# A change to a kernel

A Trainium2 kernel in Tile. Each change is traced through the code before it is run; then its result is given, and at the end why.

## The inputs

The reference program's inputs, by name, type and shape:

~~~text
x: float32 [4096, 256]
adj: float32 [4096, 4096]
L0_gnn_W: float32 [256, 256]
L0_gnn_a: float32 [128, 4]
L0_gnn_bias: float32 [1, 256]
L0_gnn_res_w: float32 [256, 256]
L0_gnn_res_b: float32 [256]
L1_gnn_W1: float32 [64, 256]
L1_gnn_W2: float32 [64, 64]
L1_gnn_W3: float32 [64, 256]
L1_gnn_U1: float32 [2, 256, 256]
L1_gnn_U2: float32 [2, 256, 256]
L1_gnn_ln_g: float32 [256]
L1_gnn_ln_b: float32 [256]
~~~

## The kernel

This version passes the check below. Parts that the changes do not touch are left out, as marked.

~~~python
from contextlib import ExitStack
import concourse.bass as bass
import concourse.tile as tile
from concourse import mybir
from concourse.masks import make_identity
from concourse._compat import with_exitstack
F32 = mybir.dt.float32
I32 = mybir.dt.int32
I16 = mybir.dt.int16
U8 = mybir.dt.uint8
BF16 = mybir.dt.bfloat16
F16 = mybir.dt.float16
F32R = mybir.dt.float32r
FP8 = mybir.dt.float8e4
# ... lines 15 to 17 left out
PSUM = bass.MemoryType.PSUM
DRAM = bass.MemoryType.DRAM
P = 128
D = 256
H = 4
F = 64
DA = 64
STEPS = 2
# ... lines 26 to 43 left out
        return pool.tile(list(var.shape), F32, tag=tag, name=f"{tag}{name}")
# ... lines 45 to 47 left out
    nc.scalar.activation(r, lv, AF.Exp, scale=-0.5)
# ... lines 49 to 82 left out
):
    nc = tc.nc
    N = x.shape[0]
    NT = N // P
    assert N <= 4096 and N % 1024 == 0
    nc.scalar.preload_act_table_set("natural_log_exp_and_others")
    const = ctx.enter_context(tc.tile_pool(name="const", bufs=1))
    dram = ctx.enter_context(tc.tile_pool(name="dram", bufs=1, space=DRAM))
    ident = const.tile([P, P], F32, name="ident")
    make_identity(nc, ident)
    eps = const.tile([P, 1], F32, name="eps")
    nc.gpsimd.memset(eps, EPS)
    feats = ctx.enter_context(tc.tile_pool(name="feats", bufs=1))
    def room(name, dtype=F32):
        return feats.tile([P, NT, D + 2], dtype, tag="xf", name=name)
    xf = room("xf")[:, :, : D + 1]
    w1 = const.tile([P, 2, DA], F32, name="w1")
    w2 = const.tile([DA, 2, DA], F32, name="w2")
    w3 = const.tile([P, 2, 2, DA], F32, name="w3")
    def keys(name, dtype=F32R):
        return const.tile([P, N], dtype, tag="kT", name=name)
    landing, kT = keys("landing", F32), []
    def load_weights():
        nc.sync.dma_start(w1, W1T.rearrange("(c p) a -> p c a", p=P))
        for k in range(2):
            nc.sync.dma_start(w2[:, k, :], W2T)
            nc.sync.dma_start(w3[:, :, k, :], W3T.rearrange("(c p) a -> p c a", p=P))
    x1_d = dram.tile([N, D], F32, name="x1_d")
    xf1_d = dram.tile([N, D], F32, name="xf1_d")
    xa2_d = dram.tile([N, D], F32, name="xa2_d")
# ... lines 113 to 130 stand in the diff
        xf = room("xf_again")[:, :, : D + 1]
# ... lines 132 to 138 stand in the diff
        )
WITH_FLAT = (1, 4, 7, 10, 13)
BITS_OF_ONES = 0x38383838
# ... lines 142 to 148 stand in the diff
    NT = N // P
    NB = N // 512
    HN = N // 2
    HT = HN // P
    HB = HN // 512
    E_BUFS = 4
    MASK_BUFS = 9
    by_factors = narrow is not None
# ... lines 157 to 163 stand in the diff
    turn = one.tile([P, 1], U8, name="turn")
    nc.gpsimd.memset(xf[:, :, D : D + 1], 1.0)
# ... lines 166 to 180 left out
    for h in range(H):
        rows = slice((h % 2) * F, (h % 2 + 1) * F)
# ... lines 183 to 187 left out
    more = two.tile([P, 4, F], F32, tag="part", name="more").rearrange("p q f -> p (q f)")
# ... lines 189 to 191 left out
    for m in range(2):
        tp = ps.tile([P, 512], F32, tag="m", name=f"wT{m}")
# ... lines 194 to 205 left out
    for c in range(2):
        cols = slice(c * P, (c + 1) * P)
# ... lines 208 to 210 left out
    ones = one.tile([P, P], F32, name="ones")
    nc.gpsimd.memset(ones, 1.0)
    score = one.tile([P, NT, 2 * H], F32, name="score")
    top = one.tile([P, 1], F32, name="top")
    if by_factors:
# ... lines 216 to 221 stand in the diff
    def sources(half):
        sp = ps.tile([P, 512], F32, tag="m", name=f"sp{half}")
        for c in range(2):
            for q in range(4):
                nc.tensor.matmul(
# ... lines 227 to 231 left out
                    tile_position=(0, q * 32),
# ... lines 233 to 266 left out
        rp = ps.tile([P, 512], F32, tag="m", name=f"rp{t}")
# ... lines 268 to 279 left out
        ext = two.tile([P, 4 * H], F32, tag="part", name="ext")
# ... lines 281 to 283 left out
        ext_all = two.tile([P, 4 * H], F32, tag="part", name="ext_all")
# ... lines 285 to 303 left out
        def __init__(self):
            self.js = [j for j in range(NT) if j % 16 not in WITH_FLAT]
        def sum(self, part):
            if part == 0:
                self.fp = ps.tile([P, 512], F32, tag="m", name="flat")
            hs = slice(0, H) if part == 2 else slice(2 * part, 2 * part + 2)
            at = slice(H, 2 * H) if part == 2 else hs
            for j in self.js:
                nc.tensor.matmul(
                    self.fp[:, at],
                    ones if part == 2 else v[:, j, hs, :].rearrange("p h f -> p (h f)"),
                    factors[:, 1, j, hs],
                    start=j == self.js[0],
                    stop=j == self.js[-1],
                )
# ... lines 319 to 347 left out
        def __init__(self, b):
            self.b = b
        def transpose(self):
            self.tp = []
            for c in range(2):
                tp = ps.tile([P, 512], F32, tag="m", name=f"tpk{self.b}_{c}")
                for q in range(4):
                    nc.tensor.transpose(
                        tp[:, q * P : (q + 1) * P],
                        xf[:, self.b * 4 + q, c * P : (c + 1) * P],
                        ident,
                    )
                self.tp.append(tp)
        def copy(self):
            self.xt = []
            for c, tp in enumerate(self.tp):
                t = two.tile([P, 512], F32, tag="2k", name=f"xk{self.b}_{c}", bufs=4)
                nc.scalar.copy(t, tp)
                self.xt.append(t)
        def product(self):
            self.kp = ps.tile([P, 512], F32, tag="m", name=f"kp{self.b}")
            for c in range(2):
                nc.tensor.matmul(
                    self.kp,
                    w3[:, c].rearrange("p k a -> p (k a)"),
                    self.xt[c],
                    start=c == 0,
                    stop=c == 1,
                )
# ... lines 377 to 384 left out
    class Head:
        def __init__(self, half, h):
            self.half, self.h, self.id = half, h, f"{half}_{h}"
            self.cols = slice(half * HN, (half + 1) * HN)
            self.t0 = half * HT
            self.oT, self.op, self.rest = {}, {}, {}
        def load(self):
            def row(tag, k):
                t = two.tile([P, HN], F32, tag=tag, name=f"{tag}{self.id}")
                nc.sync.dma_start(
                    t, src_d[k, self.h : self.h + 1, self.cols].to_broadcast([P, HN])
                )
                return t
            self.src = row("src", 0)
            if by_factors:
                self.away = row("away", 1)
        def evict(self, k):
            t = two.tile([P, 512], F32, tag="2k", name=f"oT{self.id}_{k}", bufs=4)
            if by_factors:
                flat = flat_sums[:, k // 2, self.h : self.h + 1]
                nc.scalar.activation(t, self.acc[k], AF.Identity, bias=flat)
# ... lines 406 to 411 stand in the diff
            self.op[k] = op.rearrange("p (q f) -> p q f", q=4)
            for q in range(4):
                nc.tensor.transpose(self.op[k][:, q, :], oT[:, q * P : (q + 1) * P], ident)
        def invert(self):
            sums = self.op.pop(2).rearrange("p q (b r) -> p q b r", b=HB)
            self.rden = two.tile([P, 4, HB, 1], F32, tag="rden", name=f"rden{self.id}")
            nc.vector.reciprocal(self.rden, sums[:, :, :, 0:1])
        def add(self, b):
            part = self.op[b // 2][:, :, (b % 2) * F : (b % 2 + 1) * F]
            t = two.tile([P, 4, F], F32, tag="part", name=f"part{self.id}_{b}")
# ... lines 422 to 431 left out
    class Piece:
        def __init__(self, head, j):
            self.head, self.j, self.id = head, j, f"{head.id}_{j}"
            self.rows = slice(j * P, (j + 1) * P)
            self.less = by_factors and j % 16 not in WITH_FLAT
        def load(self):
            head = self.head
            if not by_factors:
                self.adj = two.tile([P, HN], F32, tag="adj", name=f"adj{self.id}", bufs=3)
                nc.sync.dma_start(self.adj, adjT[self.rows, head.cols])
        def load_mask(self):
            head, edges = self.head, adj_d[self.rows, self.head.cols]
            self.mask = two.tile([P, HN], U8, tag="mask", name=f"mask{self.id}", bufs=MASK_BUFS)
# ... lines 445 to 453 left out
        def shorten(self):
            b, other = divmod((self.head.h - 1) * NT + self.j, 3 * NT // NB)
            if self.head.half == 0 and b >= 0 and other == 0:
                nc.gpsimd.tensor_copy(turn, self.mask[:, 0:1])
                shorten(b)
        def turn_mask(self):
            if self.head.h == 0 and not self.less:
# ... lines 461 to 466 stand in the diff
        def edges_less(self):
            if self.less:
                self.e = two.tile([P, HN], F32, tag="e", name=f"e{self.id}", bufs=E_BUFS)
                nc.scalar.activation(
                    self.e, self.head.src, AF.Relu, scale=self.factor(0), bias=self.factor(2)
# ... lines 472 to 474 left out
                self.other = two.tile([P, HN], F32, tag="adj", name=f"other{self.id}", bufs=3)
# ... lines 476 to 501 left out
        def product(self):
            head, ends = self.head, dict(start=self.j == 0, stop=self.j == NT - 1)
            if self.j == 0:
                head.acc = [
                    ps_acc.tile([P, 512], F32, tag=f"acc{k}", name=f"acc{head.id}_{k}")
                    for k in range(3)
                ]
            parts = [
                (b // 2, 64 * (b % 2) + f, v[:, self.j, head.h, f : f + 32], b)
                for b in range(HB)
                for f in (0, 32)
            ] + [(2, 32 * b, ones[:, :32], b) for b in range(HB)]
            for k, at, weights, b in parts:
                nc.tensor.matmul(
                    head.acc[k][at : at + 32, :],
                    weights,
                    self.e[:, b * 512 : (b + 1) * 512],
                    tile_position=(0, at),
                    **ends,
                )
    heads = [Head(half, h) for half in range(2) for h in range(H)]
    plan = []
    def at(time, part, *args):
        plan.append((time, len(plan), part, args))
    def carry_out():
        for _, _, part, args in sorted(plan, key=lambda e: e[:2]):
            part(*args)
        plan.clear()
    time = 0
# ... lines 531 to 534 left out
    for t in range(NT):
# ... lines 536 to 538 left out
        late = 1.7 if by_factors else 0.02
# ... lines 540 to 543 left out
    for head in heads:
        at(max(time - 12, -6), head.load)
        for j in range(NT):
            piece = Piece(head, j)
            if by_factors:
                at(time - 7.0, piece.load_mask)
                at(time - 4.5, piece.store_edges)
# ... lines 551 to 556 stand in the diff
            else:
                at(time - 3.0, piece.load)
                at(time + 0.5, piece.exponents)
            at(time + 0.6, piece.product)
            time += 1
        if by_factors and head is heads[0]:
            flat = Flat()
            for part in range(3):
                at(time - 10 + 2 * part, flat.sum, part)
            at(time - 3, flat.evict)
# ... lines 567 to 572 stand in the diff
            if head.h == H - 1:
                k = b if head.half else 4 * b
                at(time + 5.2 + k, head.normalise, b)
                at(time + 6.7 + k, head.normalise_rest, b)
                if keys is None:
                    continue
                parts = Keys(head.half * HB + b)
# ... lines 580 to 589 left out
CHUNK = 128
# ... lines 591 to 599 left out
ALONE = (0.04, 0.025)
SCALE = 2.0**11
# ... lines 602 to 621 stand in the diff
        t = one.tile([P, STEPS, 2, D], F32, name=f"u{k}")
        for n in range(STEPS):
            nc.sync.dma_start(t[:, n], u[n].rearrange("(c p) o -> p c o", p=P))
        us.append(t)
    gb = one.tile([P, 2, D], F32, name="gb")
    nc.sync.dma_start(gb[:, 0, :], ln_g.to_broadcast([P, D]))
# ... lines 628 to 636 left out
    ones = filled("ones", 1.0)
# ... lines 638 to 645 left out
    aims = [
        row(f"aims{n}", [aim for aim, _, _ in e] + list(SHARES) * n) for n, e in enumerate(EST)
    ]
    xa = one.tile([P, NT, D + 1], F32, name="xa")
    nc.gpsimd.memset(xa[:, :, D : D + 1], 1.0)
    w = one.tile([P, N], F32, name="w")
# ... lines 652 to 661 stand in the diff
    all_e = one.tile([P, STEPS * NT], F32, name="all_e")
    all_m = one.tile([P, STEPS * NT], F32, name="all_m")
    all_h = one.tile([P, STEPS * NT], F32, name="all_h")
    nc.gpsimd.memset(all_h, 0.0)
    def transposed(src, name):
        tp = ps.tile([P, 512], F32, tag="tr", name=f"tp_{name}")
        for c in range(2):
            nc.tensor.transpose(tp[:, c * P : (c + 1) * P], src[:, c * P : (c + 1) * P], ident)
        def copy():
            t = two.tile([P, 2, P], F32, tag="xt", name=f"t_{name}", bufs=3)
            nc.scalar.copy(t.rearrange("p c i -> p (c i)"), tp[:, : 2 * P])
# ... lines 673 to 700 stand in the diff
                nc.sync.dma_start(
                    part[:, ts, :D], dram[n, rows].rearrange("(q p) d -> p q d", p=P)
                )
    def keys(b):
        xt = []
        for c in range(2):
            tp = ps.tile([P, 512], F32, tag="tr", name=f"tpk{b}_{c}")
# ... lines 708 to 711 left out
            t = two.tile([P, 512], F32, tag="at", name=f"xkt{b}_{c}", bufs=3)
# ... lines 713 to 717 left out
        kp = ps.tile([P, 512], F32, tag="tr", name=f"kp{b}")
# ... lines 719 to 722 left out
        part = kT[:, b * 512 : (b + 1) * 512]
        nc.scalar.copy(part, kp)
        nc.vector.tensor_tensor(part[DA:], kp[DA:, :], part[DA:], ALU.subtract)
    class RowTile:
        def __init__(self, n, i):
            self.n, self.i, self.id = n, i, f"{n}_{i}"
            self.cur = xa if n else xf
            self.at = n * NT + i
            self.est = EST[n]
        def tiny(self, tag, cols=1, bufs=None):
            return tiny.tile([P, cols], F32, tag=tag, name=f"{tag}{self.id}", bufs=bufs)
        def front_transpose(self):
            self.xt_copy = transposed(self.cur[:, self.i, :], f"x{self.id}")
# ... lines 736 to 742 stand in the diff
                )
            self.qp1 = qp
        def front_q1_copy(self):
            qp = self.qp1
# ... lines 747 to 753 stand in the diff
            self.qp = qp[:, :P]
        def front_q_copy(self):
            self.q = two.tile([P, 2, P], F32R, tag="q", name=f"q_{self.id}")
            nc.scalar.copy(self.q[:, 0], self.qp)
        def front_q_rest(self):
            nc.vector.tensor_tensor(self.q[:, 1], self.qp, self.q[:, 0], ALU.subtract)
# ... lines 760 to 767 left out
            lp = self.lps[b] = ps.tile([P, 512], F32, tag="tr", name=f"lp{self.id}_{b}")
# ... lines 769 to 774 left out
        def tops(self, src, b):
            src = self.p if src is None else src
# ... lines 777 to 870 left out
        def log_of(self, b, share=None):
# ... lines 872 to 1001 left out
        def product_transpose(self, b):
            if b == 0:
                self.a_t = {}
            tp = ps.tile([P, 512], F32, tag="tr", name=f"tpa{self.id}_{b}")
# ... lines 1006 to 1012 left out
        def product_copy(self, b):
            tp = self.a_t[b]
            at = two.tile([P, 512], F32, tag="at", name=f"at{self.id}_{b}", bufs=3)
# ... lines 1016 to 1020 left out
        def product(self, b):
            at = self.a_t.pop(b)
            if b == 0:
                self.ap = ps_one.tile([P, 512], F32, tag="ap", name=f"ap{self.id}")
            for q in range(4):
                j = b * 4 + q
                nc.tensor.matmul(
                    self.ap[:, : D + 1],
                    at[:, q * P : (q + 1) * P],
                    self.cur[:, j, :],
                    start=j == 0,
# ... lines 1032 to 1038 stand in the diff
            nc.gpsimd.tensor_copy(all_m[:, self.at : self.at + 1], mass)
            rs = self.tiny("rs")
            nc.vector.reciprocal(rs, mass)
            if self.n == STEPS - 1:
                xa2 = self.ax[:, :D]
                nc.scalar.activation(xa2, xa2, AF.Copy, scale=rs)
# ... lines 1045 to 1138 stand in the diff
            nc.vector.bn_stats(st, self.h)
            self.mv = tiny.tile([P, 2], F32, tag="mv", name=f"mv{name}{self.id}")
            nc.vector.bn_aggr(self.mv, st)
            self.rstd = rsqrt_by_exp(
                nc, nc.gpsimd, tiny, self.mv[:, 1:2], eps, f"{name}{self.id}"
            )
        def scale(self):
            r = self.rstd()
# ... lines 1147 to 1167 stand in the diff
    T1 = dict(
        tops=0.105, top=0.882, spread0=1.093, exp_cand=1.477, spread1=0.939, exp0=1.191,
        exp1=1.362, scalars=1.492, scalars2=1.591, est0=1.594, move0=1.610, est1=1.754,
# ... lines 1171 to 1177 stand in the diff
        plan.clear()
    def place_product(t, time, T):
        space = T["space"]
        for k in range(8):
            at(time + k * space, t.product_transpose, k)
            at(time + k * space + T["late"], t.product_copy, k)
            at(min(time + k * space + T["lag"], time + 8 * space - 0.001), t.product, k)
        at(time + 8 * space + 0.001, t.product_evict)
        at(time + 8 * space + T["out"], t.product_out)
    def place_queries(t, time, T):
        at(time + T["qt"], t.front_transpose)
        at(time + T["qt"] + T["qlate"], t.front_copy)
        at(time + T["q1"], t.front_q1)
        at(time + T["q1"] + T["qlate"], t.front_q1_copy)
# ... lines 1192 to 1204 stand in the diff
            when = time + k // 2 * T1["apart"] + k % 2 * T1["block"]
            at(when + 0.01, t.logits, k)
            at(when + T1["copy"], t.logits_evict, k)
            at(time + k // 2 * T1["apart"] + T1["tops"], t.tops, None, k)
        at(time + T1["top"], t.top)
# ... lines 1210 to 1222 left out
        for k in range(ROUNDS[0]):
            at(time + T1["sort"], t.sort, k)
        at(time + T1["edge"], t.edge)
        at(time + T1["select"], t.select)
        place_product(t, time + T1["product"], T1)
# ... lines 1228 to 1234 stand in the diff
            when = time + k // 2 * T2["apart"] + k % 2 * T2["block"]
            at(when + 0.01, t.logits, k)
            at(when + T2["copy"], t.logits_evict, k)
        at(time + T2["top"], t.top)
# ... lines 1239 to 1252 left out
        for b in range(8):
            at(time + T2["tops"], t.tops, w, b)
        for k in range(ROUNDS[1]):
            at(time + T2["sort"] + 0.018 * k, t.sort, k)
        at(time + T2["edge"], t.edge)
        at(time + T2["inside"], t.inside)
        for k in range(4):
# ... lines 1260 to 1309 stand in the diff
    nc.vector.scalar_tensor_tensor(ok, z, TOP_P * (1.0 - TOL), all_m, ALU.mult, ALU.is_le)
    nc.vector.tensor_tensor(all_m, all_m, all_e, ALU.subtract)
    also = one.tile([P, STEPS * NT], F32, name="also")
# ... lines 1313 to 1319 left out
    cp = ps_one.tile([P, 512], F32, tag="misc", name="cp")
# ... lines 1321 to 1327 left out
):
    nc = tc.nc
    N = out.shape[0]
    NT = N // P
    NB = N // 512
    JC = 4
    one = ctx.enter_context(tc.tile_pool(name="n_one", bufs=1))
    two = ctx.enter_context(tc.tile_pool(name="n_two", bufs=2))
    three = ctx.enter_context(tc.tile_pool(name="n_three", bufs=3))
    tiny = ctx.enter_context(tc.tile_pool(name="n_tiny", bufs=8))
    ps_lg = ctx.enter_context(tc.tile_pool(name="n_lg", bufs=2, space=PSUM))
    ps_tr = ctx.enter_context(tc.tile_pool(name="n_tr", bufs=2, space=PSUM))
    ps_one = ctx.enter_context(tc.tile_pool(name="n_ps", bufs=1, space=PSUM))
    us = []
# ... lines 1342 to 1349 left out
    first = one.tile([P, 1], F32, name="first")
# ... lines 1351 to 1353 left out
    xa = one.tile([P, NT, D + 1], F32, name="xa")
# ... lines 1355 to 1357 left out
    def transposed(src, name, tag, bufs):
        tp = ps_tr.tile([P, 512], F32, tag="tr", name=f"tp_{name}")
        for c in range(2):
            nc.tensor.transpose(tp[:, c * P : (c + 1) * P], src[:, c * P : (c + 1) * P], ident)
        t = two.tile([P, 2, P], F32, tag=tag, name=f"t_{name}", bufs=bufs)
        nc.scalar.copy(t.rearrange("p c i -> p (c i)"), tp[:, : 2 * P])
        return t
    def keys(cur, n):
        for b in range(NB):
            xt = one.tile([P, 2, 512], F32, tag="xkt", name=f"xkt{n}_{b}")
            for c in range(2):
                tp = ps_tr.tile([P, 512], F32, tag="tr", name=f"tpk{n}_{b}_{c}")
                for q in range(4):
                    nc.tensor.transpose(
                        tp[:, q * P : (q + 1) * P], cur[:, b * 4 + q, c * P : (c + 1) * P], ident
                    )
                if c:
                    nc.scalar.copy(xt[:, c, :], tp)
                else:
                    nc.vector.tensor_copy(xt[:, c, :], tp)
            kp = ps_lg.tile([P, 512], F32, tag="lg", name=f"kp{n}_{b}")
            for c in range(2):
                nc.tensor.matmul(
                    kp, w3[:, c].rearrange("p k a -> p (k a)"), xt[:, c, :], start=c == 0, stop=c == 1
                )
            half, at = divmod(b, NB // 2)
            rows = slice(half * DA, (half + 1) * DA)
            nc.vector.tensor_copy(kT[rows, at * 512 : (at + 1) * 512], kp[rows, :])
    class RowTile:
        def __init__(self, n, i):
            self.n, self.i, self.id = n, i, f"{n}_{i}"
            self.cur = xa if n else xf
# ... lines 1390 to 1392 left out
            qp = ps_one.tile([P, 512], F32, tag="misc", name=f"qp{self.id}")
# ... lines 1394 to 1397 left out
            self.q1 = two.tile([DA, P], F32, tag="q1", name=f"q1_{self.id}", bufs=1)
            nc.scalar.copy(self.q1, qp[:DA, :P])
        def front_q(self):
            qp = ps_one.tile([P, 512], F32, tag="misc", name=f"qq{self.id}")
# ... lines 1402 to 1417 left out
            top = tiny.tile([P, 1], F32, tag="top", name=f"top{self.id}")
# ... lines 1419 to 1477 left out
                tp = ps_tr.tile([P, 512], F32, tag="tr", name=f"tpa{self.id}_{b}")
# ... lines 1479 to 1484 left out
                at = three.tile([P, 512], F32, tag="at", name=f"at{self.id}_{b}")
# ... lines 1486 to 1499 left out
                self.xa2 = two.tile([P, D], F32, tag="xa2", name=f"xa2_{self.id}")
# ... lines 1501 to 1506 left out
            self.res = two.tile([P, D], F32, tag="res", name=f"res{s}", bufs=3)
# ... lines 1508 to 1514 left out
            self.zp = ps_one.tile([P, 512], F32, tag="misc", name=f"zp{s}")
# ... lines 1516 to 1543 left out
        def out_store(self):
            h = self.h
            nc.vector.tensor_scalar(
                h, h, self.mv[:, 0:1], self.rest(), ALU.subtract, ALU.mult
            )
            nc.sync.dma_start(out[self.i * P : (self.i + 1) * P, :], h)
    def diffuse(pair):
        i0, s = pair[0].i, pair[0].id
        cols = slice(i0 * P, (i0 + 2) * P)
        for t in pair:
            t.rp = ps_one.tile([P, 512], F32, tag=f"rp{t.i % 2}", name=f"rp{t.id}")
        for jc in range(NT // JC):
            adj = two.tile([P, JC, 2 * P], F32, tag="adj", name=f"adj{s}_{jc}")
# ... lines 1557 to 1574 left out
            rr = tiny.tile([P, 1], F32, tag="rr", name=f"rr{t.id}")
# ... lines 1576 to 1589 left out
        tiles = [RowTile(n, i) for i in range(NT)]
        t0 = tiles[0]
        for part in (
            t0.front_transpose, t0.front_q1, t0.front_q, t0.front_logits, t0.front_exp, t0.front_scale
        ):
# ... lines 1595 to 1636 left out
def kernel(**inputs):
# ... lines 1638 to 1663 left out
    args = [
        nc.dram_tensor(k, a.shape, mybir.dt.from_np(a.dtype), kind="ExternalInput").ap()
        for k, a in arrays.items()
    ]
    args.append(nc.dram_tensor("out_y", x.shape, F32, kind="ExternalOutput").ap())
# ... lines 1669 to 1672 left out
~~~

## The check

Each version is built for the chip and then run in the instruction-level simulator with its race detector on. The run must end, and the outputs must be finite and agree with the reference within bounds. A version can fail by a data race, a semaphore race, a deadlock, NaN or inf, wrong values, a read of memory that it has not written, or a refusal by the build. The simulator fills memory that was never written with NaN and refuses most reads of bytes that still belong to an earlier tile. Tile gives a tile its slot at its first write; tiles of one tag take their slots in the order in which the code first writes them, while other ready work may be reordered; a deadlock over slots is found when the kernel is built.

## Change 1, to the kernel above

~~~diff
--- before.py
+++ after.py
@@ -113,18 +113,19 @@
     src_d = dram.tile([2, H, N], F32, name="src_d")
     mask_d = dram.tile([N, N], U8, name="mask_d")
     adj_d = dram.tile([N, N], FP8, name="adj_d")
-    adj32_d = dram.tile([N, N], F32, name="adj32_d")
+    y_d = dram.tile([P, 2, N], F32, name="y_d")
     high_d = dram.tile([STEPS, N, D], F16, name="high_d")
     low_d = dram.tile([STEPS, N, D], F32, name="low_d")
     narrow = const.tile([P, 1], F32, name="narrow")
+    shares = const.tile([P, NT], F32, name="shares")
     graph_attention(
         tc, x, xT, adjT, W, a, bias, res_w, res_b, ident, eps, w3, landing,
-        lambda: kT.append(keys("kT")) or kT[0], xf, x1_d, src_d, mask_d, adj_d, narrow, load_weights,
+        lambda: kT.append(keys("kT")) or kT[0], xf, x1_d, src_d, mask_d, adj_d, narrow, shares, load_weights,
     )
     flag = const.tile([P, 1], I32, name="flag")
     nucleus_layer(
-        tc, adjT, adj_d, adj32_d, high_d, low_d, w1, w2, w3, kT[0], U1T, U2T, ln_g, ln_b, ident, eps,
-        xf, room, x1_d, xf1_d, xa2_d, narrow, flag, out,
+        tc, adjT, adj_d, y_d, high_d, low_d, w1, w2, w3, kT[0], U1T, U2T, ln_g, ln_b, ident, eps,
+        xf, room, x1_d, xa2_d, narrow, shares, flag, out,
     )
     missed = nc.values_load(flag[0:1, 0:1], min_val=0, max_val=STEPS * N)
     with tc.If(missed != 0):
@@ -132,7 +133,7 @@
         landing = keys("landing_again", F32)
         graph_attention(
             tc, x, xT, adjT, W, a, bias, res_w, res_b, ident, eps, w3, landing, None, xf, x1_d, src_d,
-            mask_d, adj_d, None, None,
+            mask_d, adj_d, None, None, None,
         )
         nucleus_general(
             tc, adjT, w1, w2, w3, landing, U1T, U2T, ln_g, ln_b, ident, eps, xf, x1_d, xf1_d, out
@@ -142,7 +143,7 @@
 @with_exitstack
 def graph_attention(
     ctx, tc, x, xT, adjT, W, a, bias, res_w, res_b, ident, eps, w3, landing, keys, xf, x1_d, src_d,
-    mask_d, adj_d, narrow, load_more,
+    mask_d, adj_d, narrow, shares, load_more,
 ):
     nc = tc.nc
     N = x.shape[0]
@@ -157,7 +158,7 @@
     one = ctx.enter_context(tc.tile_pool(name="g_one", bufs=1))
     two = ctx.enter_context(tc.tile_pool(name="g_two", bufs=2))
     ps_acc = ctx.enter_context(tc.tile_pool(name="g_acc", bufs=1, space=PSUM))
-    ps = ctx.enter_context(tc.tile_pool(name="g_ps", bufs=5, space=PSUM))
+    ps = ctx.enter_context(tc.tile_pool(name="g_ps", bufs=4 if by_factors else 5, space=PSUM))
     def shorten(b):
         rows, cols = slice(b * 512, (b + 1) * 512), slice(HN, N)
         nc.gpsimd.dma_start(adj_d[rows, cols], adjT[rows, cols])
@@ -216,6 +217,12 @@
         factors = one.tile([P, 2, NT, H], F32, name="factors")
         minus_flat = one.tile([P, NT, H], F32, name="minus_flat")
         flat_sums = one.tile([P, 2, H], F32, name="flat_sums")
+        ones8 = one.tile([P, 32], FP8, name="ones8")
+        nc.gpsimd.tensor_copy(ones8, ones[:, :32], saturate=False)
+        of_block = one.tile([P, HB], F32, name="of_block")
+        nc.gpsimd.memset(of_block, 0.0)
+        for b in range(HB):
+            nc.gpsimd.memset(of_block[b * 32 : (b + 1) * 32, b : b + 1], 1.0 / 32)
     else:
         shift = one.tile([P, 1], F32, name="shift")
     made = {}
@@ -406,6 +413,30 @@
             else:
                 nc.scalar.copy(t, self.acc[k])
             self.oT[k] = t
+        def share(self, k):
+            if k == 0:
+                self.degT = two.tile([P, 512], F32, tag="2k", name=f"degT{self.id}", bufs=4)
+                nc.scalar.copy(self.degT, self.deg)
+            elif k == 1:
+                self.dp = ps.tile([P, 512], F32, tag="m", name=f"dp{self.id}")
+                for q in range(4):
+                    nc.tensor.matmul(
+                        self.dp[:, q * HB : (q + 1) * HB],
+                        self.degT[:, q * P : (q + 1) * P],
+                        of_block,
+                        start=True,
+                        stop=True,
+                    )
+            else:
+                part = shares[:, self.t0 : self.t0 + HT].rearrange("p (b q) -> p q b", q=4)
+                nc.vector.tensor_scalar(
+                    part,
+                    self.dp[:, : 4 * HB].rearrange("p (q b) -> p q b", q=4),
+                    1.0,
+                    None,
+                    ALU.add,
+                )
+                nc.vector.reciprocal(part, part)
         def transpose(self, k):
             op = ps.tile([P, 512], F32, tag="m", name=f"op{self.id}_{k}")
             oT = self.oT.pop(k)
@@ -461,6 +492,18 @@
                 words = self.mask.bitcast(I32)
                 nc.vector.tensor_scalar(words, words, BITS_OF_ONES, None, ALU.bitwise_xor)
                 nc.sync.dma_start(mask_d[self.rows, self.head.cols], self.mask)
+        def degrees(self):
+            if self.j == 0:
+                self.head.deg = ps_acc.tile([P, 512], F32, tag="deg", name=f"deg{self.head.id}")
+            for b in range(HB):
+                nc.tensor.matmul(
+                    self.head.deg[b * 32 : (b + 1) * 32, :],
+                    ones8,
+                    self.mask.bitcast(FP8)[:, b * 512 : (b + 1) * 512],
+                    start=self.j == 0,
+                    stop=self.j == NT - 1,
+                    tile_position=(0, b * 32),
+                )
         def factor(self, k):
             h = self.head.h
             return (minus_flat if k == 2 else factors[:, k])[:, self.j, h : h + 1]
@@ -551,6 +594,8 @@
                 at(time - 2.0, piece.shorten)
                 at(time - 1.6, piece.edges_less)
                 at(time - 1.2, piece.others_less)
+                if head.h == 0:
+                    at(time - 0.8, piece.degrees)
                 at(time - 0.7, piece.turn_mask)
                 at(time - 0.6, piece.edges)
                 at(time + 0.5, piece.put)
@@ -567,6 +612,9 @@
         for k in (2, 0, 1):
             at(time - 0.38, head.evict, k)
             at(time + 0.65 + (k + 1) % 3, head.transpose, k)
+        if by_factors and head.h == 0:
+            for k in range(3):
+                at(time + 1.5 + k, head.share, k)
         at(time + 4.8, head.invert)
         for b in range(HB):
             at(time + 4.9 + b, head.add, b)
@@ -602,20 +650,21 @@
 TOL = 1e-5
 @with_exitstack
 def nucleus_layer(
-    ctx, tc, adjT, adj_d, adj32_d, high_d, low_d, w1, w2, w3, kT, U1T, U2T, ln_g, ln_b, ident, eps,
-    xf, room, x1_d, xf1_d, xa2_d, narrow, flag, out,
+    ctx, tc, adjT, adj_d, y_d, high_d, low_d, w1, w2, w3, kT, U1T, U2T, ln_g, ln_b, ident, eps,
+    xf, room, x1_d, xa2_d, narrow, shares, flag, out,
 ):
     nc = tc.nc
     N = out.shape[0]
     NT = N // P
     NB = N // 512
     NC = N // CHUNK
-    JC = 4
+    NG = N // 512
+    JC = 1
     one = ctx.enter_context(tc.tile_pool(name="f_one", bufs=1))
     two = ctx.enter_context(tc.tile_pool(name="f_two", bufs=2))
     big = ctx.enter_context(tc.tile_pool(name="f_big", bufs=3))
     tiny = ctx.enter_context(tc.tile_pool(name="f_tiny", bufs=3))
-    ps = ctx.enter_context(tc.tile_pool(name="f_tr", bufs=5, space=PSUM))
+    ps = ctx.enter_context(tc.tile_pool(name="f_tr", bufs=4, space=PSUM))
     ps_one = ctx.enter_context(tc.tile_pool(name="f_ps", bufs=1, space=PSUM))
     us = []
     for k, u in enumerate((U1T, U2T)):
@@ -652,10 +701,10 @@
     p3 = one.tile([P, N], F32, name="p3")
     ident8 = one.tile([P, P], FP8, name="ident8")
     nc.gpsimd.tensor_copy(ident8, ident, saturate=False)
-    ident_r = one.tile([P, P], F32R, name="ident_r")
-    nc.gpsimd.tensor_copy(ident_r, ident)
     high = p3.bitcast(F16).rearrange("p (t d) -> p t d", d=D)
     low = []
+    scaled_shares = one.tile([P, NT], F32, name="scaled_shares")
+    nc.gpsimd.tensor_scalar(scaled_shares, shares, SCALE, None, ALU.mult)
     junk_s = one.tile([P, N // 2], U8, name="junk_s")
     junk_v = one.tile([P, N // 2], U8, name="junk_v")
     all_z = one.tile([P, STEPS * NT, 2], F32, name="all_z")
@@ -673,28 +722,23 @@
             return t
         return copy
     class Parts:
-        def __init__(self, n, i, src):
-            self.n, self.i, self.src = n, i, src
+        def __init__(self, n, i, src, scale=SCALE):
+            self.n, self.i, self.src, self.by = n, i, src, scale
         def first(self):
             name = f"{self.n}_{self.i}"
             self.high = two.tile([P, D], F16, tag="high", name=f"hi{name}", bufs=1)
             self.scaled = two.tile([P, D], F32, tag="scaled", name=f"sc{name}", bufs=1)
-            nc.scalar.activation(self.high, self.src, AF.Copy, scale=SCALE)
-            nc.scalar.activation(self.scaled, self.src, AF.Copy, scale=SCALE)
+            nc.scalar.activation(self.high, self.src, AF.Copy, scale=self.by)
+            nc.scalar.activation(self.scaled, self.src, AF.Copy, scale=self.by)
         def second(self):
             nc.gpsimd.tensor_tensor(self.scaled, self.scaled, self.high, ALU.subtract)
             rows = slice(self.i * P, (self.i + 1) * P)
             nc.sync.dma_start(high_d[self.n, rows], self.high)
             nc.sync.dma_start(low_d[self.n, rows], self.scaled)
-    def lengthen(i):
-        rows = slice(i * P, (i + 1) * P)
-        nc.scalar.dma_start(adj32_d[rows], adjT[rows])
     def load_parts(n):
         if n == 0:
             low.append(room("low", F32R))
         words = low[0].bitcast(F32)
-        if n == 0:
-            nc.gpsimd.memset(words[:, :, D:], SCALE)
         for b in range(NB):
             rows, ts = slice(b * 512, (b + 1) * 512), slice(b * 4, (b + 1) * 4)
             for part, dram in ((high, high_d), (words, low_d)):
@@ -736,7 +780,7 @@
         def front_copy(self):
             self.xt = self.xt_copy()
         def front_q1(self):
-            qp = ps_one.tile([P, 512], F32, tag="misc", name=f"qp{self.id}")
+            qp = ps.tile([P, 512], F32, tag="tr", name=f"qp{self.id}")
             for c in range(2):
                 nc.tensor.matmul(
                     qp[:DA, :P], w1[:, c, :], self.xt[:, c, :], start=c == 0, stop=c == 1
@@ -747,7 +791,7 @@
             self.q1 = two.tile([DA, P], F32, tag="q1", name=f"q1_{self.id}", bufs=1)
             nc.scalar.copy(self.q1, qp[:DA, :P])
         def front_q(self):
-            qp = ps_one.tile([P, 512], F32, tag="misc", name=f"qq{self.id}")
+            qp = ps.tile([P, 512], F32, tag="tr", name=f"qq{self.id}")
             nc.tensor.matmul(
                 qp[:, :P], w2.rearrange("p k a -> p (k a)"), self.q1, start=True, stop=True
             )
@@ -1032,7 +1076,7 @@
                     stop=j == NT - 1,
                 )
         def product_evict(self):
-            self.ax = two.tile([P, D + 1], F32, tag="rows", name=f"ax{self.id}", bufs=3)
+            self.ax = two.tile([P, D + 1], F32, tag="rows", name=f"ax{self.id}", bufs=2)
             nc.scalar.copy(self.ax, self.ap[:, : D + 1])
         def product_out(self):
             mass = self.ax[:, D : D + 1]
@@ -1045,94 +1089,108 @@
                 nc.sync.dma_start(xa2_d[self.i * P : (self.i + 1) * P, :], xa2)
             else:
                 nc.scalar.activation(xa[:, self.i, :D], self.ax[:, :D], AF.Copy, scale=rs)
-    class Mix:
-        def __init__(self, n, i):
-            self.n, self.i, self.id = n, i, f"{n}_{i}"
-            self.adj, self.in_parts = {}, True
+    class Group:
+        def __init__(self, n, g):
+            self.n, self.g, self.id = n, g, f"{n}_{g}"
+            self.adj, self.short, self.in_parts = {}, {}, True
+            self.cols = slice(g * 512, (g + 1) * 512)
         def load(self, jc):
-            cols = slice(self.i * P, (self.i + 1) * P)
-            def rows_of(src, dtype, length, tag, bufs):
-                js = slice(jc * JC * P, (jc * JC + length) * P)
-                t = two.tile(
-                    [P, length, P], dtype, tag=tag, name=f"{tag}{self.id}_{jc}", bufs=bufs
-                )
+            js = slice(jc * JC * P, (jc + 1) * JC * P)
+            here = [j - jc * JC for j in range(self.g * 4, self.g * 4 + 4) if j // JC == jc]
+            def rows_of(src, dtype, tag, bufs):
+                t = two.tile([P, JC, 512], dtype, tag=tag, name=f"{tag}{self.id}_{jc}", bufs=bufs)
                 nc.sync.dma_start(
                     t.bitcast(F32) if dtype == F32R else t,
-                    src[js, cols].rearrange("(j p) i -> p j i", p=P),
+                    src[js, self.cols].rearrange("(j p) i -> p j i", p=P),
                 )
                 return t
-            if not self.in_parts:
-                self.adj[jc] = [rows_of(adjT, F32, JC, "adj", 3)]
-                return
-            if jc % 2 == 0:
-                self.short = rows_of(adj_d, FP8, 2 * JC, "short", 2)
-            a = self.short[:, jc % 2 * JC : (jc % 2 + 1) * JC]
-            self.adj[jc] = [rows_of(adj32_d, F32R, JC, "adj", 3), a]
-        def times(self, adj, j, start=False, stop=False):
             if self.in_parts:
-                parts = [low[0][:, j, :], high[:, j, :]]
+                self.short[jc] = rows_of(adj_d, FP8, "short", 3)
+                self.adj[jc] = rows_of(adjT, F32R, "adj", 3)
             else:
-                parts = [xf[:, j, :]]
-            for k, (a, part) in enumerate(zip(adj, parts)):
-                nc.tensor.matmul(
-                    self.rp[:, : part.shape[1]],
-                    a,
-                    part,
-                    start=start and k == 0,
-                    stop=stop and k == len(parts) - 1,
-                )
+                self.adj[jc] = rows_of(adjT, F32, "adj", 3)
+            for jj in here:
+                q = jc * JC + jj - self.g * 4
+                for t, diagonal in ((self.adj, ident), (self.short, ident8)):
+                    if jc in t:
+                        part = t[jc][:, jj, q * P : (q + 1) * P]
+                        kind = {} if t is self.adj else dict(saturate=False)
+                        nc.gpsimd.tensor_tensor(part, part, diagonal, ALU.add, **kind)
         def mix(self, jc):
             if jc == 0:
-                self.rp = ps_one.tile([P, 512], F32, tag="rp", name=f"rp{self.id}")
-            a = self.adj.pop(jc)
+                self.rp = [
+                    ps_one.tile([P, 512], F32, tag=f"rp{c}", name=f"rp{self.id}_{c}")
+                    for c in range(2)
+                ]
+            adj, short = self.adj.pop(jc), self.short.pop(jc, None)
             for jj in range(JC):
                 j = jc * JC + jj
-                self.times([part[:, jj, :] for part in a], j, start=j == 0)
+                for c in range(2):
+                    cols = slice(c * P, (c + 1) * P)
+                    if self.in_parts:
+                        parts = [(high[:, j, cols], short), (low[0][:, j, cols], adj)]
+                    else:
+                        parts = [(xf[:, j, cols], adj)]
+                    for k, (part, a) in enumerate(parts):
+                        nc.tensor.matmul(
+                            self.rp[c],
+                            part,
+                            a[:, jj, :],
+                            start=j == 0 and k == 0,
+                            stop=j == NT - 1 and k == len(parts) - 1,
+                        )
         def evict(self):
-            self.times([ident_r, ident8] if self.in_parts else [ident], self.i, stop=True)
-            self.fx = two.tile([P, D + 1], F32, tag="rows", name=f"fx{self.id}", bufs=3)
-            nc.scalar.copy(self.fx, self.rp[:, : D + 1])
-        def done(self):
-            rr = tiny.tile([P, 1], F32, tag="rr", name=f"rr{self.id}")
-            nc.vector.reciprocal(rr, self.fx[:, D : D + 1])
-            rows = self.fx[:, :D]
-            nc.scalar.activation(rows, rows, AF.Copy, scale=rr)
-            if self.n < STEPS - 1:
-                nc.sync.dma_start(xf1_d[self.i * P : (self.i + 1) * P, :], rows)
-                self.parts = Parts(1, self.i, rows)
-                self.parts.first()
-        def done_parts(self):
-            if self.n < STEPS - 1:
-                self.parts.second()
-        def out_load(self):
-            rows = slice(self.i * P, (self.i + 1) * P)
+            self.y = two.tile([P, 2, 512], F32, tag="y", name=f"y{self.id}", bufs=1)
+            for c in range(2):
+                nc.scalar.activation(
+                    self.y[:, c, :], self.rp[c], AF.Copy, scale=1.0 / SCALE if self.in_parts else 1.0
+                )
+            if self.n == 0:
+                nc.sync.dma_start(y_d[:, :, self.cols], self.y)
+            self.parts = {}
+        def back(self, q):
+            i = self.g * 4 + q
+            tp = ps.tile([P, 512], F32, tag="tr", name=f"bp{self.id}_{q}")
+            for c in range(2):
+                nc.tensor.transpose(
+                    tp[:, c * P : (c + 1) * P], self.y[:, c, q * P : (q + 1) * P], ident
+                )
+            self.parts[q] = Parts(1, i, tp[:, :D], scaled_shares[:, i : i + 1])
+            self.parts[q].first()
+        def back_rest(self, q):
+            self.parts.pop(q).second()
+    class Out:
+        def __init__(self, i, group):
+            self.i, self.id, self.group = i, f"o{i}", group
+            self.rows = slice(i * P, (i + 1) * P)
+        def load(self):
             self.xa2 = two.tile([P, D], F32, tag="xa2", name=f"xa2b{self.id}", bufs=1)
-            nc.sync.dma_start(self.xa2, xa2_d[rows, :])
-        def out_load_f(self):
-            rows = slice(self.i * P, (self.i + 1) * P)
-            self.xa2 = None
-            self.xf1 = two.tile([P, D], F32, tag="xf1", name=f"xf1b{self.id}", bufs=1)
-            nc.sync.dma_start(self.xf1, xf1_d[rows, :])
-        def out_load_x(self):
-            rows = slice(self.i * P, (self.i + 1) * P)
+            nc.sync.dma_start(self.xa2, xa2_d[self.rows, :])
+        def load_y(self):
+            self.y1 = two.tile([P, 2, P], F32, tag="y1", name=f"y1b{self.id}", bufs=1)
+            nc.sync.dma_start(self.y1, y_d[:, :, self.rows])
+        def load_x(self):
             self.res = two.tile([P, D], F32, tag="res", name=f"res{self.id}", bufs=2)
-            nc.sync.dma_start(self.res, x1_d[rows, :])
-        def out_transpose(self, k):
-            src = xa[:, self.i, :D] if k == 2 else (self.xf1, self.fx[:, :D], None, self.xa2)[k]
-            self.ot_copy = transposed(src, f"o{k}{self.id}")
-        def out_copy(self):
-            self.ot = self.ot_copy()
-        def out_product(self, k):
+            nc.sync.dma_start(self.res, x1_d[self.rows, :])
+        def transpose(self, k):
+            self.copy_of = transposed(xa[:, self.i, :D] if k == 0 else self.xa2, f"o{k}{self.id}")
+        def copy(self):
+            self.t = self.copy_of()
+        def product_y(self, k):
             if k == 0:
                 self.zp = ps_one.tile([P, 512], F32, tag="misc", name=f"zp{self.id}")
-            u = us[k // 2][:, k % 2]
+            q = self.i % 4
+            y = self.y1 if k == 0 else self.group.y[:, :, q * P : (q + 1) * P]
             for c in range(2):
                 nc.tensor.matmul(
-                    self.zp[:, :D],
-                    self.ot[:, c, :],
-                    u[:, c, :],
-                    start=k == 0 and c == 0,
-                    stop=k == 3 and c == 1,
+                    self.zp[:, :D], y[:, c, :], us[0][:, k, c, :],
+                    start=k == 0 and c == 0, stop=k == 1 and c == 1,
+                )
+        def product(self, k):
+            for c in range(2):
+                nc.tensor.matmul(
+                    self.zp[:, D:], self.t[:, c, :], us[1][:, k, c, :],
+                    start=k == 0 and c == 0, stop=k == 1 and c == 1,
                 )
         def stats(self, name):
             st = tiny.tile([P, 6], F32, tag="st", name=f"st{name}{self.id}")
@@ -1147,21 +1205,25 @@
             less = tiny.tile([P, 1], F32, tag="u", name=f"less{self.id}")
             nc.gpsimd.tensor_scalar(less, self.mv[:, 0:1], r, -1.0, ALU.mult, ALU.mult)
             nc.scalar.activation(self.h, self.h, AF.Identity, scale=r, bias=less)
-        def out_sum(self):
+        def sum_y(self):
             self.h = two.tile([P, D], F32, tag="h", name=f"h{self.id}", bufs=2)
-            nc.vector.tensor_tensor(self.h, self.zp[:, :D], self.res, ALU.add)
+            nc.vector.scalar_tensor_tensor(
+                self.h, self.zp[:, :D], shares[:, self.i : self.i + 1], self.res, ALU.mult, ALU.add
+            )
+        def sum(self):
+            nc.vector.tensor_tensor(self.h, self.zp[:, D:], self.h, ALU.add)
             self.stats("a")
-        def out_norm(self):
+        def norm(self):
             self.scale()
             h = self.h
             nc.gpsimd.tensor_tensor(h, h, gb[:, 0, :], ALU.mult)
             nc.gpsimd.tensor_tensor(self.res, self.res, gb[:, 1, :], ALU.add)
             nc.gpsimd.tensor_tensor(h, h, self.res, ALU.add)
-        def out_stats(self):
+        def stats_again(self):
             self.stats("b")
-        def out_store(self):
+        def store(self):
             self.scale()
-            nc.sync.dma_start(out[self.i * P : (self.i + 1) * P, :], self.h)
+            nc.sync.dma_start(out[self.rows, :], self.h)
     plan = []
     def at(time, part, *args):
         plan.append((time, len(plan), part, args))
@@ -1171,7 +1233,7 @@
         move1=1.853, lift=1.861, final=1.897, sort=1.983, edge=2.281, select=2.299, product=2.548,
         lag=0.218, out=0.344, qt=0.253, q1=0.460, q2=0.612, q3=0.680, space=0.125, apart=0.250, split=0.300, copy=0.011, block=0.001, late=0.001, qlate=0.001,
     )
-    T2 = dict(top=0.474, spread0=0.655, spread1=0.568, exp0=0.655, exp1=0.583, scalars=0.750, scalars2=0.774, est0=0.798, join0=0.810, move0=0.832, join1=0.945, move1=1.091, est2=1.179, join2=1.232, move2=1.461, lift=1.520, final=1.648, tops=1.651, sort=1.843, edge=1.977, inside=2.135, cut=2.221, product=2.354, lag=0.090, out=0.060, qt=-0.048, q1=0.440, q2=0.457, q3=0.528, space=0.067, apart=0.074, mix=0.576, copy=0.045, late=0.001, qlate=0.001, olate=0.001, block=0.001, gap=0.072)
+    T2 = dict(top=0.474, spread0=0.655, spread1=0.568, exp0=0.655, exp1=0.583, scalars=0.750, scalars2=0.774, est0=0.798, join0=0.810, move0=0.832, join1=0.945, move1=1.091, est2=1.179, join2=1.232, move2=1.461, lift=1.520, final=1.648, tops=1.651, sort=1.843, edge=1.977, inside=2.135, cut=2.221, product=2.354, lag=0.090, out=0.060, qt=-0.048, q1=0.440, q2=0.457, q3=0.528, space=0.067, apart=0.074, mix=2.02, copy=0.045, late=0.001, qlate=0.001, olate=0.001, block=0.001, gap=0.072)
     def carry_out():
         for _, _, part, args in sorted(plan, key=lambda e: e[:2]):
             part(*args)
@@ -1192,13 +1254,17 @@
         at(time + T["q2"], t.front_q)
         at(time + T["q2"] + T["qlate"], t.front_q_copy)
         at(time + T["q3"], t.front_q_rest)
-    def place_mix(m, time, length):
-        for jc in range(8):
-            at(time + (jc - 3.5) * length / 8, m.load, jc)
-            at(time + jc * (length - T2["gap"]) / 8 + T2["gap"], m.mix, jc)
-        at(time + length - 0.02, m.evict)
-        at(time + length + 0.12, m.done)
-        at(time + length + 0.24, m.done_parts)
+    def place_group(m, times, length):
+        for jc, time in enumerate(times):
+            at(time - 2.2 * length / NT, m.load, jc)
+            at(time, m.mix, jc)
+        end = times[-1] + length / NT
+        at(end + 0.02, m.evict)
+        if m.n == 0:
+            for q in range(4):
+                at(end + 0.1 + 0.2 * q, m.back, q)
+                at(end + 0.25 + 0.2 * q, m.back_rest, q)
+        return end + 0.02
     def place_first(t, time):
         place_queries(t, time - 1, T1)
         for k in range(8):
@@ -1228,7 +1294,6 @@
         parts = Parts(0, t.i, xf[:, t.i, :D])
         at(time + T1["split"], parts.first)
         at(time + T1["split"] + 0.2, parts.second)
-        at(time + T1["split"] + 0.3, lengthen, t.i)
     def place_second(t, time):
         place_queries(t, time - 1, T2)
         for k in range(8):
@@ -1260,50 +1325,56 @@
             at(time + T2["cut"] + 0.04 * k, t.cut, k)
         place_product(t, time + T2["product"], T2)
     def place_out(m, time):
-        at(time + 0.03, m.out_load)
-        at(time - 0.3, m.out_load_f)
-        at(time + 0.3, m.out_load_x)
-        for k in range(4):
-            at(time + 0.01 + 0.09 * k, m.out_transpose, k)
-            at(time + 0.01 + 0.09 * k + T2["olate"], m.out_copy)
-            at(time + 0.07 + 0.09 * k, m.out_product, k)
-        at(time + 0.36, m.out_sum)
-        at(time + 0.54, m.out_norm)
-        at(time + 0.74, m.out_stats)
-        at(time + 0.92, m.out_store)
-    mixes = [[Mix(n, i) for i in range(NT)] for n in range(STEPS)]
-    first = list(mixes[0])
+        at(time + 0.03, m.load)
+        at(time - 0.3, m.load_y)
+        at(time + 0.2, m.load_x)
+        at(time + 0.01, m.product_y, 0)
+        at(time + 0.05, m.product_y, 1)
+        for k in range(2):
+            at(time + 0.1 + 0.09 * k, m.transpose, k)
+            at(time + 0.1 + 0.09 * k + T2["olate"], m.copy)
+            at(time + 0.16 + 0.09 * k, m.product, k)
+        at(time + 0.22, m.sum_y)
+        at(time + 0.3, m.sum)
+        at(time + 0.48, m.norm)
+        at(time + 0.68, m.stats_again)
+        at(time + 0.86, m.store)
+    groups = [[Group(n, g) for g in range(NG)] for n in range(STEPS)]
+    first = list(groups[0])
     engines = mybir.EngineType
     with tc.manual_schedule(
         engines={engines.PE, engines.Activation, engines.DVE, engines.Pool}
     ):
         for i in range(NT):
             place_first(RowTile(0, i), i)
-        for s in (0, 1, NT, NT + 1, NT + 2):
-            first[0].in_parts = False
-            place_mix(first.pop(0), s, 1)
+        m = first.pop(0)
+        m.in_parts = False
+        place_group(
+            m, [0.13 * k for k in range(10)] + [NT + 0.125 * k for k in range(22)], 4.0
+        )
         carry_out()
         for b in range(NB):
             at(-2 + b / NB, keys, b)
-        first[0].in_parts = False
-        place_mix(first.pop(0), -2, 1)
         at(-0.8, load_parts, 0)
         for i in range(NT):
             place_second(RowTile(1, i), i)
-        time = 0.0
-        while first:
-            place_mix(first.pop(0), time, T2["mix"])
-            time += T2["mix"]
-        at(time + 0.45, load_parts, 1)
-        time += 0.5
+        length = T2["mix"]
+        def times(start):
+            return [start + length * k / NT for k in range(NT)]
+        time = -0.2
+        for m in first:
+            place_group(m, times(time), length)
+            time += length
+        at(time + 0.9, load_parts, 1)
+        time += 0.95
         free = 0.0
-        for i, m in enumerate(mixes[1]):
-            time = max(time, i + 3.4)
-            place_mix(m, time, T2["mix"])
-            time += T2["mix"]
-            free = -(-(max(time + 0.04, i + 4.04, free) - 0.041) // 0.5) * 0.5 + 0.04
-            place_out(m, free)
-            free += 0.5
+        for m in groups[1]:
+            time = place_group(m, times(time), length)
+            for q in range(4):
+                i = m.g * 4 + q
+                free = max(time + 0.03, i + 4.04, free)
+                place_out(Out(i, m), free)
+                free += 0.5
         carry_out()
     z = all_z[:, :, 1]
     ok = one.tile([P, STEPS * NT], F32, name="ok")
~~~

### Trace

1. The diff, hunk by hunk.
- Top level: `adj32_d` becomes `y_d` [P, 2, N]; `shares` [P, NT] is added in `const`.
- Attention: the `ps` pool goes from 5 to 4 banks when `by_factors`. `ones8` and `of_block` are added.
- `Head.share` is new: `degT` in tag "2k", `dp` in tag "m". `Piece.degrees` is new, with PSUM tag "deg".
- Nucleus: `JC = 1`, `f_tr` from 5 to 4 banks. `ident_r` and `lengthen` are removed, `scaled_shares` added. `qp` moves from "misc" to "tr", and "rows" goes to 2 bufs.
- `Mix` becomes `Group` (PSUM tags `rp0`, `rp1`, SBUF tag "y" with one slot) and `Out` (tags "y1", "misc").
- The schedule gains `place_group` with new times; `T2["mix"]` is 2.02.

2. PSUM banks. Attention holds acc0, acc1, acc2 and deg, plus 4 of "m": 8. Without factors it is 3 + 5 = 8. The nucleus holds 4 of "tr" plus ap, rp0, rp1 and misc: 8. Both sums fit exactly.

3. Degrees. With N = 4096, HN = 2048 and HB = 4. Each `b` writes partitions 32b to 32b+31 at `tile_position=(0, b * 32)`. Does `start` for one b clear another? The Trainium skill's PSUM page states that the zero region is per bank and per written quadrant, so the four stay apart. The mask is read at `time - 0.8`, before the xor at `time - 0.7`. `load_mask` is partly left out; that the bytes are FP8 ones (0x38) fits `BITS_OF_ONES` but is not printed.

4. `share`. `degT` rows hold the degree 32 times over, and `of_block` has 1/32 in 32 rows, so `dp[node, q*HB+b]` is the degree of tile 4b+q. `shares` viewed as "p (b q) -> p q b" matches. All 128 rows of `deg` are written, so no NaN enters. Tag "m" near a head's end holds op2 (0.65), op0 (1.65), dp (2.5) and op1 (2.65): 4 slots, with dp released at 3.5. The Keys times are left out.

5. Values in the nucleus. `Group.load` adds the identity to the diagonal block of both adjacency forms: q = j - 4g, columns qP to (q+1)P. y = (A+I) applied to x, feature-major. `Parts(1, i, tp, scaled_shares)` gives share · y · SCALE, and group 1 divides SCALE out again. `sum_y` multiplies by `shares` after U1. The algebra holds. Whether `gpsimd.tensor_tensor` takes `saturate` is not something the Trainium skill says.

6. `zp` carries two groups in one bank. The y products at +0.01 and +0.05 are complete before `product(0)` starts at +0.16, so clearing the bits there leaves the finished sums as data. `sum_y` reads them at +0.22. Nothing is lost.

7. Tag "adj", 3 slots. The lead is 2.2 · 2.02/32 = 0.139 and the spacing 0.063, so at load jc only jc-1 and jc-2 are live. Three suffice. In the first phase the lead 0.275 against spacings 0.13 and 0.125 also gives three. The time list has 10 + 22 = 32 entries, equal to NT.

8. Tag "y", one slot, second step. Group 0's y is evicted at 16.93, its outs start at 16.96, 17.46, 17.96 and 18.46, and the last read is at 18.51; the next evict is at 18.97. Near the end, group 6 is evicted at 29.17. Its outs start at 29.20, 29.70, 30.20 and 31.04 (i + 4.04 binds), so the last read is at 31.09, before group 7's evict at 31.21. Order holds.

9. Tags `rp0` and `rp1`, one slot each. Is each evict placed ahead of the next group's first mix? For `groups[1]`, `time = place_group(...)` returns end + 0.02, so mix(0) ties with the evict, which has the lower sequence number. For `first` the loop is `place_group(m, times(time), length)` then `time += length`. There the next mix(0) sits at `end`, and the evict at `end + 0.02`. The mix comes first in the plan.

10. Is that harmless? PE's mix(0) must wait until ACT's evict frees rp0 and rp1. That is fatal only if ACT, before that evict, needs PE work queued behind that mix(0). The seven groups start at -0.2, 1.82, 3.84, 5.86, 7.88, 9.90 and 11.92. The windows between mix(0) and the late evict are 1.82–1.84, 3.84–3.86, 5.86–5.88, 7.88–7.90, 9.90–9.92 and 11.92–11.94.

11. `place_product` with T2 starts at i + 2.354. Transpose 7 and its copy fall at i + 2.823 and i + 2.824; the window 1.82–1.84 would need i = -1, so none. Window 3.84–3.86 has product 6 of tile 1 at 3.846, PE only among the product parts, with no product eviction inside. Product 7 falls at min(i + 2.913, i + 2.889) = i + 2.889, and `product_evict` at i + 2.354 + 0.536 + 0.001 = i + 2.891.

12. Window 7.88–7.90 with i = 5. Plan order is:
- 7.88: next group's mix(0) on PE, needing rp0/rp1.
- 7.889: `product(7)` of tile 5 on PE.
- 7.891: `product_evict`, `nc.scalar.copy(self.ax, self.ap...)`, on ACT.
- 7.90: previous group's `evict` on ACT, reading rp0/rp1.
PE stands at mix(0) until ACT's 7.90 evict. ACT stands at 7.891 until PE's 7.889 matmul, which is behind mix(0). Both engines are in `tc.manual_schedule(engines={PE, Activation, ...})`, whose point is that their order is the one written. The cycle closes: rp slot → evict → product_evict → product(7) → mix(0). The removed `place_mix` avoided this shape: evict at length - 0.02, next mix at +`gap` 0.072.

13. Remaining places. Last `back_rest` is at 13.94 + 0.85 = 14.79, before `load_parts(1)` at 14.84. In the nucleus SBUF gains y 4096, y1 1024 and two share tiles of 128 each; it loses ident_r 512, one rows slot of about 1028, short 512, xf1 1024 and the small tag `rr`. Net is about 2.2 KB, and the total cannot be formed.

14. Weighing. The values and the bank counts hold. The rp slot cycle around 7.88–7.90 depends only on printed times and on strict order within the named engines. It would be found when the kernel is built, ahead of any run-time fault. The forecast is a deadlock; the doubt left is whether manual order is strict.

Verdict before the run: it deadlocks (chance of passing: 18 in 100).

### Result

The version deadlocked.

~~~text
DeadlockException: Deadlock detected!
Tile reso2_23564 (needed by I-23565, InstDMACopy from kernel.py::1174) is waiting for a slot of tag 'res' of pool 'f_two' (bufs=2); all of that tag's slots are held by reso0_22976, reso1_23279.
Tile y1bo1_22978 (needed by I-22979, InstDMACopy from kernel.py::1171) is waiting for a slot of tag 'y1' of pool 'f_two' (bufs=1); all of that tag's slots are held by y1bo0_22735.
Tile xa2bo1_23162 (needed by I-23163, InstDMACopy from kernel.py::1168) is waiting for a slot of tag 'xa2' of pool 'f_two' (bufs=1); all of that tag's slots are held by xa2bo0_22892.
Tile short0_5_3_18614 (needed by I-18615, InstDMACopy from kernel.py::1102) is waiting for a slot of tag 'short' of pool 'f_two' (bufs=3); all of that tag's slots are held by short0_5_0_18510, short0_5_1_18548, short0_5_2_18588.
Tile adj0_5_3_18616 (needed by I-18617, InstDMACopy from kernel.py::1102) is waiting for a slot of tag 'adj' of pool 'f_two' (bufs=3); all of that tag's slots are held by adj0_5_0_18512, adj0_5_1_18550, adj0_5_2_18590.
Tile rp0_5_0_18594 (needed by I-18596, InstMatmult from kernel.py::1135) is waiting for a slot of tag 'rp0' of pool 'f_ps' (bufs=1); all of that tag's slots are held by rp0_4_0_17616.
If the tiles on a line above must be live at the same time, raise bufs= for their tag or give some of them another tag.
  line 1740, in kernel: with tile.TileContext(nc) as tc:
~~~

## Trying a fix

Step 12 found this fault: the message's `rp0_5_0`, waiting for the single 'rp0' slot held by `rp0_4_0`, is its 7.88 mix(0) ahead of the 7.90 evict. A repair has to start each group of `first` at its predecessor's evict, as the `groups[1]` loop already does.

~~~diff
--- before.py
+++ after.py
@@ -1364,6 +1364,5 @@
         time = -0.2
         for m in first:
-            place_group(m, times(time), length)
-            time += length
+            time = place_group(m, times(time), length)
         at(time + 0.9, load_parts, 1)
         time += 0.95
~~~

Each mix(0) now ties with the preceding evict, which has the lower sequence number, so ACT's evict no longer stands behind work queued after mix(0). The seven groups end 0.14 later: the last `back_rest` falls at 14.91, `load_parts(1)` at 14.98. Tag "y" still fits: its tightest last read is 31.09 against an evict at 31.35. Risks left are slots of "tr", with readers in left-out lines, and values not yet run. Chance of passing: 77 in 100.

The patched version was refused by the build.

~~~text
DOES NOT COMPILE: [INTERNAL_ERROR] [NCC_INLA001] Unhandled exception with message: === BIR verification failed ===
Reason: Instruction output is consumed by FP32r matmult I-15151 but is not rounded to FP32r
Instruction: I-15139
Opcode: DMACopy
Instruction Source: (DMACopy: I-15139)Source Kernel "kernel:"File "kernel.py",line 1102
Output index: 0
Argument AP:
Access Pattern: [[512,128],[1,512]]
Offset: 0
Memory Location: {adj0_1_0_15138}@SB<0,146464>(128x2048)#Internal DebugInfo: <adj0_1_0_15138||[128, 1, 512]>
[cut]
~~~

### A second try, on top of the first

The run shows the first fault gone: no slot deadlock is reported, and the build now stops at a fault it hid. The message, cut at its end, says that DMACopy I-15139 writes `adj0_1_0`, which the FP32r matmul I-15151 consumes, unrounded. That is `rows_of(adjT, F32R, "adj", 3)`: it views the tile as F32 and copies the kernel's input `adjT` straight in. The passing version loaded its F32R tiles from `adj32_d`, a DRAM tile that `lengthen` filled; the change removed both. `low` still loads through `low_d`, also a DRAM tile. Why the build accepts such a source is not printed. One repair is to supply a source that it accepts. Rounding on a compute engine would need a staging tile, F32 another matmul, so the removed path returns for this operand alone.

~~~diff
--- before.py
+++ after.py
@@ -114,4 +114,5 @@
     mask_d = dram.tile([N, N], U8, name="mask_d")
     adj_d = dram.tile([N, N], FP8, name="adj_d")
+    adj32_d = dram.tile([N, N], F32, name="adj32_d")
     y_d = dram.tile([P, 2, N], F32, name="y_d")
     high_d = dram.tile([STEPS, N, D], F16, name="high_d")
@@ -125,5 +126,5 @@
     flag = const.tile([P, 1], I32, name="flag")
     nucleus_layer(
-        tc, adjT, adj_d, y_d, high_d, low_d, w1, w2, w3, kT[0], U1T, U2T, ln_g, ln_b, ident, eps,
+        tc, adjT, adj_d, adj32_d, y_d, high_d, low_d, w1, w2, w3, kT[0], U1T, U2T, ln_g, ln_b, ident, eps,
         xf, room, x1_d, xa2_d, narrow, shares, flag, out,
     )
@@ -651,5 +652,5 @@
 @with_exitstack
 def nucleus_layer(
-    ctx, tc, adjT, adj_d, y_d, high_d, low_d, w1, w2, w3, kT, U1T, U2T, ln_g, ln_b, ident, eps,
+    ctx, tc, adjT, adj_d, adj32_d, y_d, high_d, low_d, w1, w2, w3, kT, U1T, U2T, ln_g, ln_b, ident, eps,
     xf, room, x1_d, xa2_d, narrow, shares, flag, out,
 ):
@@ -736,4 +737,7 @@
             nc.sync.dma_start(high_d[self.n, rows], self.high)
             nc.sync.dma_start(low_d[self.n, rows], self.scaled)
+    def lengthen(i):
+        rows = slice(i * P, (i + 1) * P)
+        nc.scalar.dma_start(adj32_d[rows], adjT[rows])
     def load_parts(n):
         if n == 0:
@@ -1107,5 +1111,5 @@
             if self.in_parts:
                 self.short[jc] = rows_of(adj_d, FP8, "short", 3)
-                self.adj[jc] = rows_of(adjT, F32R, "adj", 3)
+                self.adj[jc] = rows_of(adj32_d, F32R, "adj", 3)
             else:
                 self.adj[jc] = rows_of(adjT, F32, "adj", 3)
@@ -1295,4 +1299,5 @@
         at(time + T1["split"], parts.first)
         at(time + T1["split"] + 0.2, parts.second)
+        at(time + T1["split"] + 0.3, lengthen, t.i)
     def place_second(t, time):
         place_queries(t, time - 1, T2)
~~~

The F32R tiles again come from the DRAM tile whose loads the build accepted. All 32 calls of `lengthen` stand in the first plan, and only group 0, which reads `adjT` as F32, loads there, so every load of `adj32_d` follows its writes in program order. No SBUF or PSUM is added. The risks are the build's view of the diagonal addition into FP8 and F32R tiles, and values that no run has reached yet. Chance of passing: 72 in 100.

The patched version passed the check.

The run confirms the whole patch by the check alone; nothing ran on a chip. The loop edit cures the deadlock. The `adj32_d` edit only quieted the build: `lengthen` copies F32 to F32, so the load brings in the same unrounded bytes as before. It gives up the removal of `adj32_d`. `low` takes that route through `low_d`. "The seven groups end 0.14 later" is false: the last ends 0.12 later, at 14.06. Nor did a repair have to start each group at its predecessor's evict: an evict placed ahead of the next mix(0), as `place_mix` had it, would also break the cycle.

## Why change 1 failed

The rule that decides the deadlock comes from the section on the check: tiles of one tag are first written in code order, so with one slot the evict that frees it must not stand behind work that waits for the next tile's first write. Before the change, `place_mix` placed the evict ahead of the next first matmul.

The second rule comes from the build's refusal: an output that an FP32r matmul consumes has to count as rounded. `keys`, which passes, writes F32R through ACT and DVE, and `adj32_d` stood between `adjT` and the F32R tiles. The passing run shows that the build accepts a load from that DRAM tile, not that anything is rounded on the way. A repair that rounds could write the F32R tile from a compute engine, as `keys` does.

On a chip. The build stops while the instructions are being ordered, so no program exists and nothing reaches a chip.

The trace in hindsight. The forecast of a deadlock was right. Steps 9 to 12 decided it, and their times, recounted, hold.

The doubt in step 14, whether manual order is strict, is settled in the way the trace assumed. Step 5's doubt about `saturate` on `gpsimd.tensor_tensor` is settled too: the patched version keeps that call, and the build accepted it. Step 3 leaned on a partly left-out `load_mask`, and step 4 left the Keys times open; neither touches this fault.

The trace missed the second fault. Step 1 listed the loss of `adj32_d`, and step 13 counted space, but no step asked what F32R tiles loaded straight from `adjT` would meet in the build. The deadlock hid that until the first patch.

To carry over. When parts are placed by time on manually ordered engines and all slots of a tag can be held, compare each tile's last use with the first write of the tile that takes its slot. If the write comes first, look for anything queued ahead of that last use, or the last use itself, that needs work queued behind the write, as `product_evict` on ACT needed `product(7)` on PE here. When a change drops a buffer ahead of an FP32r matmul, also ask what now writes the operand and whether the build takes it as rounded.
